# Mamba block: later z-half input projections, and the SiLU of z moved into the tile's own scan with separate semaphores for the two gates

A Trainium2 kernel in raw Bass, reviewed for correctness before it was run.

## The reference

~~~python
import numpy as np
import jax
import jax.numpy as jnp
def _softmax(x, axis=-1):
    return jax.nn.softmax(x, axis=axis)
def _gelu(x):
    return jax.nn.gelu(x, approximate=True)
def _silu(x):
    return jax.nn.silu(x)
def _sigmoid(x):
    return jax.nn.sigmoid(x)
def _layernorm(x, axis=-1, eps=1e-05):
    m = jnp.mean(x, axis=axis, keepdims=True)
    v = jnp.var(x, axis=axis, keepdims=True)
    return (x - m) / jnp.sqrt(v + eps)
def _scatter_add(tgt, idx, src, axis=0):
    return tgt.at[idx].add(src)
def _segment_sum(src, seg, n):
    return jax.ops.segment_sum(src, seg, n)
kernel_name = 'mk_seq_postln_d1_jaxref_r4_fc0ddc'
def setup_inputs(seed: int=0):
    np.random.seed(seed)
    _w = jnp.asarray
    def _L0_attn_setup():
        import jax, jax.numpy as jnp
        import numpy as np
        D_MODEL, D_STATE, D_CONV, D_INNER = (256, 16, 4, 512)
        BATCH, SEQ = (2, 512)
        key = jax.random.key(seed)
        ks = jax.random.split(key, 12)
        s = 0.02
        inp = {'x': jax.random.normal(ks[0], (BATCH, SEQ, D_MODEL), jnp.float32), 'W_in': jax.random.normal(ks[1], (D_MODEL, 2 * D_INNER), jnp.float32) * s, 'b_in': jnp.zeros((2 * D_INNER,), jnp.float32), 'conv_w': jax.random.normal(ks[2], (D_INNER, 1, D_CONV), jnp.float32) * s, 'conv_b': jnp.zeros((D_INNER,), jnp.float32), 'W_x': jax.random.normal(ks[3], (D_INNER, 2 * D_STATE), jnp.float32) * s, 'b_x': jnp.zeros((2 * D_STATE,), jnp.float32), 'W_dt': jax.random.normal(ks[4], (D_INNER, D_INNER), jnp.float32) * s, 'b_dt': jnp.zeros((D_INNER,), jnp.float32), 'A_log': jnp.log(jnp.tile(jnp.arange(1, D_STATE + 1, dtype=jnp.float32), (D_INNER, 1))), 'D': jnp.ones((D_INNER,), jnp.float32), 'W_out': jax.random.normal(ks[5], (D_INNER, D_MODEL), jnp.float32) * s, 'b_out': jnp.zeros((D_MODEL,), jnp.float32)}
        return inp
    _L0_attn_in = _L0_attn_setup()
    def _L0_ffn_setup():
        import jax, jax.numpy as jnp
        import numpy as np
        D_IN, D_HID = (256, 1024)
        def _ternary(key, shape):
            return jax.random.randint(key, shape, -1, 2).astype(jnp.float32)
        def _tlin(x, w, s):
            return jnp.einsum('bsi,oi->bso', x, w) * s
        key = jax.random.key(seed)
        ks = jax.random.split(key, 12)
        inv = lambda fan: 1.0 / np.sqrt(fan).astype(np.float32)
        return {'x': jax.random.normal(ks[0], (4, 512, D_IN), dtype=jnp.float32), 'w1_w': _ternary(ks[1], (D_HID, D_IN)), 'w1_s': jax.random.uniform(ks[2], (D_HID,), dtype=jnp.float32) * inv(D_IN), 'w2_w': _ternary(ks[3], (D_HID, D_IN)), 'w2_s': jax.random.uniform(ks[4], (D_HID,), dtype=jnp.float32) * inv(D_IN), 'h1_w': _ternary(ks[5], (D_HID, D_HID)), 'h1_s': jax.random.uniform(ks[6], (D_HID,), dtype=jnp.float32) * inv(D_HID), 'h2_w': _ternary(ks[7], (D_HID, D_HID)), 'h2_s': jax.random.uniform(ks[8], (D_HID,), dtype=jnp.float32) * inv(D_HID), 'w3_w': _ternary(ks[9], (D_IN, D_HID)), 'w3_s': jax.random.uniform(ks[10], (D_IN,), dtype=jnp.float32) * inv(D_HID)}
    _L0_ffn_in = _L0_ffn_setup()
    _d = {'L0_attn_x': _L0_attn_in['x'], 'L0_attn_W_in': _L0_attn_in['W_in'], 'L0_attn_b_in': _L0_attn_in['b_in'], 'L0_attn_conv_w': _L0_attn_in['conv_w'], 'L0_attn_conv_b': _L0_attn_in['conv_b'], 'L0_attn_W_x': _L0_attn_in['W_x'], 'L0_attn_b_x': _L0_attn_in['b_x'], 'L0_attn_W_dt': _L0_attn_in['W_dt'], 'L0_attn_b_dt': _L0_attn_in['b_dt'], 'L0_attn_A_log': _L0_attn_in['A_log'], 'L0_attn_D': _L0_attn_in['D'], 'L0_attn_W_out': _L0_attn_in['W_out'], 'L0_attn_b_out': _L0_attn_in['b_out'], 'L0_ffn_w1_w': _L0_ffn_in['w1_w'], 'L0_ffn_w1_s': _L0_ffn_in['w1_s'], 'L0_ffn_w2_w': _L0_ffn_in['w2_w'], 'L0_ffn_w2_s': _L0_ffn_in['w2_s'], 'L0_ffn_h1_w': _L0_ffn_in['h1_w'], 'L0_ffn_h1_s': _L0_ffn_in['h1_s'], 'L0_ffn_h2_w': _L0_ffn_in['h2_w'], 'L0_ffn_h2_s': _L0_ffn_in['h2_s'], 'L0_ffn_w3_w': _L0_ffn_in['w3_w'], 'L0_ffn_w3_s': _L0_ffn_in['w3_s']}
    _x0 = _d['L0_attn_x']
    _d['L0_attn_x'] = jax.random.normal(jax.random.fold_in(jax.random.key(seed), 1), (2, 4096, 256), dtype=_x0.dtype)
    del _x0
    return _d
def reference(L0_attn_x, L0_attn_W_in, L0_attn_b_in, L0_attn_conv_w, L0_attn_conv_b, L0_attn_W_x, L0_attn_b_x, L0_attn_W_dt, L0_attn_b_dt, L0_attn_A_log, L0_attn_D, L0_attn_W_out, L0_attn_b_out, L0_ffn_w1_w, L0_ffn_w1_s, L0_ffn_w2_w, L0_ffn_w2_s, L0_ffn_h1_w, L0_ffn_h1_s, L0_ffn_h2_w, L0_ffn_h2_s, L0_ffn_w3_w, L0_ffn_w3_s):
    def _L0_attn_ref(x, W_in, b_in, conv_w, conv_b, W_x, b_x, W_dt, b_dt, A_log, D, W_out, b_out):
        import jax, jax.numpy as jnp
        import numpy as np
        D_MODEL, D_STATE, D_CONV, D_INNER = (256, 16, 4, 512)
        BATCH, SEQ = (2, 512)
        d_inner, d_state = A_log.shape
        d_conv = conv_w.shape[-1]
        bsz, seq_len, _ = x.shape
        xz = x @ W_in + b_in
        xh, z = jnp.split(xz, 2, axis=-1)
        xc = jnp.transpose(xh, (0, 2, 1))
        xc = jax.lax.conv_general_dilated(xc, conv_w, window_strides=(1,), padding=[(d_conv - 1, 0)], dimension_numbers=('NCH', 'OIH', 'NCH'), feature_group_count=d_inner)
        xc = xc + conv_b[None, :, None]
        xh = jax.nn.silu(jnp.transpose(xc, (0, 2, 1)))
        A = -jnp.exp(A_log)
        x_dbl = xh @ W_x + b_x
        Bmat = x_dbl[..., d_state:]
        delta = jax.nn.softplus(xh @ W_dt + b_dt)
        def step(h, inp):
            d_t, b_t, u_t = inp
            dA = jnp.exp(d_t[:, :, None] * A)
            dBu = d_t[:, :, None] * b_t[:, None, :] * u_t[:, :, None]
            h = dA * h + dBu
            return (h, h.sum(-1))
        h0 = jnp.zeros((bsz, d_inner, d_state), x.dtype)
        _, ys = jax.lax.scan(step, h0, (jnp.swapaxes(delta, 0, 1), jnp.swapaxes(Bmat, 0, 1), jnp.swapaxes(xh, 0, 1)))
        y = jnp.swapaxes(ys, 0, 1) + xh * D
        y = y * jax.nn.silu(z)
        return y @ W_out + b_out
    def _L0_ffn_ref(x, w1_w, w1_s, w2_w, w2_s, h1_w, h1_s, h2_w, h2_s, w3_w, w3_s):
        import jax, jax.numpy as jnp
        import numpy as np
        D_IN, D_HID = (256, 1024)
        def _ternary(key, shape):
            return jax.random.randint(key, shape, -1, 2).astype(jnp.float32)
        def _tlin(x, w, s):
            return jnp.einsum('bsi,oi->bso', x, w) * s
        h = jax.nn.silu(_tlin(x, w1_w, w1_s)) * _tlin(x, w2_w, w2_s)
        h = jax.nn.gelu(_tlin(h, h1_w, h1_s), approximate=False)
        h = jax.nn.gelu(_tlin(h, h2_w, h2_s), approximate=False)
        return _tlin(h, w3_w, w3_s)
    x = L0_attn_x
    x = _layernorm(x + _L0_attn_ref(x, L0_attn_W_in, L0_attn_b_in, L0_attn_conv_w, L0_attn_conv_b, L0_attn_W_x, L0_attn_b_x, L0_attn_W_dt, L0_attn_b_dt, L0_attn_A_log, L0_attn_D, L0_attn_W_out, L0_attn_b_out), axis=-1)
    x = _layernorm(x + _L0_ffn_ref(x, L0_ffn_w1_w, L0_ffn_w1_s, L0_ffn_w2_w, L0_ffn_w2_s, L0_ffn_h1_w, L0_ffn_h1_s, L0_ffn_h2_w, L0_ffn_h2_s, L0_ffn_w3_w, L0_ffn_w3_s), axis=-1)
    return x
_drawn_inputs = setup_inputs
def setup_inputs(seed=0):
    import zlib
    import numpy as np
    out = dict(_drawn_inputs(seed))
    spreads = {'L0_attn_b_in': (0.0, 0.8),
     'L0_attn_conv_b': (0.0, 0.8),
     'L0_attn_b_x': (0.0, 0.8),
     'L0_attn_b_dt': (0.0, 0.8),
     'L0_attn_D': (1.0, 0.6),
     'L0_attn_b_out': (0.0, 0.8)}
    factors = {'L0_attn_W_in': 8.0,
     'L0_attn_conv_w': 8.0,
     'L0_attn_W_x': 8.0,
     'L0_attn_W_dt': 8.0,
     'L0_attn_A_log': 8.0,
     'L0_attn_W_out': 8.0,
     'L0_ffn_w1_w': 8.0,
     'L0_ffn_w1_s': 8.0,
     'L0_ffn_w2_w': 8.0,
     'L0_ffn_w2_s': 8.0,
     'L0_ffn_h1_w': 8.0,
     'L0_ffn_h1_s': 8.0,
     'L0_ffn_h2_w': 8.0,
     'L0_ffn_h2_s': 8.0,
     'L0_ffn_w3_w': 8.0,
     'L0_ffn_w3_s': 8.0}
    for name, (base, spread) in spreads.items():
        noise = np.random.default_rng([zlib.crc32(name.encode()), seed]).standard_normal(out[name].shape)
        drawn = base * np.exp(spread * noise) if base else spread * noise
        out[name] = jnp.asarray(drawn.astype(out[name].dtype))
    for name, factor in factors.items():
        out[name] = (out[name] * factor).astype(out[name].dtype)
    return out
~~~

## The kernel before

This version passed the check below.

Parts that the change does not touch are left out, as marked.

~~~python
from contextlib import ExitStack
import concourse.bass as bass
from concourse import mybir
F32 = mybir.dt.float32
F32R = mybir.dt.float32r
ALU = mybir.AluOpType
ACT = mybir.ActivationFunctionType
P = 128
T = 512
TB = T // P
LN_EPS = 1e-5
EXP_LN = "natural_log_exp_and_others"
def mamba_block(nc, w, x, x1, b_scratch):
    NBATCH, SEQ, DM = x.shape
    DI, NS = w["A_log"].shape
    NTAP = w["conv_w"].shape[2]
    G = DI // P
    KM = DM // P
    Q = 4
    NQ = NS // Q
    STEPS = NQ * G
    S = SEQ // T
    NPROJ = 2 * G
    NFRONT = KM + NPROJ + 1 + G
    FB = 3
    DVE_HALVES = (1, 2, 4, 5, 6, 8, 11, 13)
    POOL_HALVES = ()
    HALVES = tuple(sorted(DVE_HALVES + POOL_HALVES))
    PROJ_STEPS = (1, 2, 5, 6)
    TAP_STEP = 3
    CONV_STEP = 4
    SILU_STEP = 8
    B_STEP = 9
    DT_STEP = 11
    Y_GROUPS = 2
    OUT_STEPS = (3, 4)
    RES_STEPS = (4, 5)
    NORM_STEP = 7
    ROOT_STEP = 8
    SCALE_STEP = 9
    X_STEP = 10
    assert NBATCH == 2 and NFRONT % FB == 0 and STEPS == 16 and len(HALVES) % 2 == 0 and NPROJ == 2 * len(PROJ_STEPS)
    ctx = ExitStack()
    with ctx:
        def sb(name, shape, dt=F32):
            return ctx.enter_context(nc.sbuf_tensor(name, shape, dt))
        def sem(name):
            return ctx.enter_context(nc.semaphore(name))
        w_in = sb("w_in", [P, KM, 2 * DI])
        w_dt = sb("w_dt", [P, G, DI])
        w_b = sb("w_b", [P, G, NS])
        w_out = sb("w_out", [P, G, DM])
        b_in = sb("b_in", [P, NPROJ])
        conv_w = sb("conv_w", [P, G, NTAP])
        conv_b = sb("conv_b", [P, G])
        b_dt = sb("b_dt", [P, G])
        d_skip = sb("d_skip", [P, G])
        b_b = sb("b_b", [NS, 1])
        b_out = sb("b_out", [P, DM])
        a_log = sb("a_log", [P, G, NS])
        a_neg = sb("a_neg", [P, G, NS])
        ident = sb("ident", [P, P])
        x_tok = sb("x_tok", [P, 2, TB, DM])
        xT = sb("xT", [P, KM, T])
        xh_pad = sb("xh_pad", [P, G, NTAP - 1 + T])
        carry = sb("carry", [P, 2, G, NTAP - 1])
        u = sb("u", [P, 2, G, T])
        zs = sb("zs", [P, 2, G, T])
        dt_raw = sb("dt_raw", [P, T])
        dt_exp = sb("dt_exp", [P, T])
        dt_ln = sb("dt_ln", [P, T])
        dt_tmp = sb("dt_tmp", [P, T])
        delta = sb("delta", [P, 2, G, T])
        du = sb("du", [P, 2, G, T])
        b_rows = xT[0:NS, 0, :]
        b_all = sb("b_all", [P, NS, T])
        decay = sb("decay", [P, 2, Q, T])
        drive = sb("drive", [P, 2, Q, T])
        h = sb("h", [P, 2, Q, T])
        pairs = sb("pairs", [P, 2, Q // 2, T])
        state = sb("state", [P, 2, G, NS])
        r = sb("r", [P, TB, DM])
        stats = sb("stats", [P, TB, 6])
        mv = sb("mv", [P, TB, 2])
        rs = sb("rs", [P, 4, TB])
        ysum = [ctx.enter_context(nc.psum_tensor(f"ysum{g}", [P, T], F32)) for g in range(G)]
        front = [ctx.enter_context(nc.psum_tensor(f"front{i}", [P, T], F32)) for i in range(FB)]
        attn = ctx.enter_context(nc.psum_tensor("attn", [P, 2, DM], F32))
        weights_in = sem("weights_in")
        ident_zero = sem("ident_zero")
        ident_ready = sem("ident_ready")
        a_ready = sem("a_ready")
        a_exp = sem("a_exp")
        x_loaded = [sem(f"x_loaded{b}") for b in range(2)]
        front_full = sem("front_full")
        front_evac = sem("front_evac")
        first_tap = sem("first_tap")
        conv_done = sem("conv_done")
        carried = sem("carried")
        gates = sem("gates")
        act_chain = sem("act_chain")
        dve_chain = sem("dve_chain")
        delta_done = sem("delta_done")
        du_done = sem("du_done")
        b_stored = sem("b_stored")
        b_loaded = [sem(f"b_loaded{q}") for q in range(NQ)]
        decay_done = sem("decay_done")
        drive_done = sem("drive_done")
        scanned = sem("scanned")
        saved = sem("saved")
        h_summed = sem("h_summed")
        dve_halved = sem("dve_halved")
        pool_halved = sem("pool_halved")
        y_done = sem("y_done")
        y_evac = sem("y_evac")
        attn_full = sem("attn_full")
        x_used = sem("x_used")
        residual = sem("residual")
        rs_ln = sem("rs_ln")
        var_ready = sem("var_ready")
        x1_ready = sem("x1_ready")
        x1_stored = sem("x1_stored")
        sp_passed = sem("sp_passed")
        dve_passed = sem("dve_passed")
        SOFT = 4
        block = ctx.enter_context(nc.Block())
        weight_loads = [
            (w_in[:], w["W_in"].rearrange("(k p) n -> p k n", p=P)),
            (w_dt[:], w["W_dt"].rearrange("(k p) n -> p k n", p=P)),
            (w_b[:], w["W_x"].rearrange("(k p) n -> p k n", p=P)[:, :, NS:2 * NS]),
            (w_out[:], w["W_out"].rearrange("(k p) n -> p k n", p=P)),
            (b_in[:], w["b_in"].rearrange("(k p) -> p k", p=P)),
            (conv_w[:], w["conv_w"].rearrange("(k p) o t -> p k (o t)", p=P)),
            (conv_b[:], w["conv_b"].rearrange("(k p) -> p k", p=P)),
            (b_dt[:], w["b_dt"].rearrange("(k p) -> p k", p=P)),
            (d_skip[:], w["D"].rearrange("(k p) -> p k", p=P)),
            (b_b[:], w["b_x"].rearrange("(n o) -> n o", o=1)[NS:2 * NS, :]),
            (b_out[:], w["b_out"].rearrange("(o n) -> o n", o=1).broadcast_to([P, DM])),
            (a_log[:], w["A_log"].rearrange("(k p) n -> p k n", p=P)),
        ]
        WEIGHTS = 16 * len(weight_loads)
# ... lines 142 to 149 left out
        def is_first(s, b):
            return isinstance(s, int) and s == 0 and b == 0
        def wait_halved(eng, n, i):
            steps, halved = (DVE_HALVES, dve_halved) if i in DVE_HALVES else (POOL_HALVES, pool_halved)
# ... lines 154 to 158 left out
        def halve(eng, i):
            slot = HALVES.index(i) % 2
            return eng.tensor_tensor(pairs[:, slot], h[:, i % 2, 0:Q // 2, :], h[:, i % 2, Q // 2:Q, :], ALU.add)
        def is_last(s, b):
            return isinstance(s, int) and s == S - 1 and b == 1
        def wait(eng, semaphore, value):
            if not (isinstance(value, int) and value <= 0):
                eng.wait_ge(semaphore, value)
        @block.sync
        def _(sp):
# ... lines 169 to 173 left out
            def move_b(n, between=lambda: None):
                for q in range(NQ):
                    wait(sp, b_loaded[q], 16 * n)
                wait(sp, front_evac, NFRONT * n + KM + NPROJ + 1)
                sp.dma_start(b_scratch, b_rows).then_inc(b_stored, 16)
                wait(sp, b_stored, 16 * n + 16)
# ... lines 180 to 195 left out
            def tile(s, b):
                n = 2 * s + b
                if not is_first(s, b):
                    store_x1(s if b == 1 else s - 1, 1 - b, n - 1)
                if is_last(s, b):
                    return
                def next_x():
                    if not (isinstance(s, int) and s == S - 1):
                        wait(sp, x_used, n + 1)
                        sp.sem_inc(sp_passed, 1)
                        load_x(s + 1, b)
                move_b(n + 1, next_x)
            for_tiles(sp, tile)
            store_x1(S - 1, 1, 2 * S - 1)
            sp.wait_ge(x1_stored, 16 * 2 * S)
        @block.gpsimd
        def _(pool):
            nc.gpsimd.memset(ident[:], 0.0).then_inc(ident_zero, 1)
            pool.wait_ge(ident_zero, 1)
            nc.gpsimd.affine_select(out=ident[:], in_=ident[:], compare_op=ALU.not_equal, fill=1.0,
                                    base=0, pattern=[[-1, P]], channel_multiplier=1).then_inc(ident_ready, 1)
            def tile(s, b):
                n = 2 * s + b
                for q in range(NQ):
                    pool.wait_ge(b_loaded[q], 16 * n + 16)
                    for g in range(G):
                        i = q * G + g
                        if q == 0:
                            pool.wait_ge(du_done, G * n + g + 1)
                        for k in range(0, Q, 2):
                            wait(pool, scanned, Q * (STEPS * n + i - 2) + k + 2)
                            nc.gpsimd.tensor_tensor(
                                drive[:, i % 2, k:k + 2], b_all[:, q * Q + k:q * Q + k + 2, :],
                                du[:, b, g:g + 1, :].broadcast_to([P, 2, T]), ALU.mult
                            ).then_inc(drive_done, 1)
            for_tiles(pool, tile)
        @block.scalar
        def _(act):
            act.wait_ge(weights_in, WEIGHTS)
            act.preload_act_table_set(EXP_LN)
            nc.scalar.activation(a_neg[:], a_log[:], ACT.Exp).then_inc(a_exp, 1)
            def evacuate(n, i, dst, bias=None):
                act.wait_ge(front_full, NFRONT * n + i + 1)
                rows = dst.shape[0]
                if bias is None:
                    nc.scalar.copy(dst, front[i % FB][:rows, :]).then_inc(front_evac, 1)
                else:
                    nc.scalar.activation(dst, front[i % FB][:rows, :], ACT.Identity, bias=bias
                                         ).then_inc(front_evac, 1)
            def front_part(n, b, i, half):
                if i == 0:
                    wait(act, b_stored, 16 * n)
                    evacuate(n, half, xT[:, half, :])
                elif i in PROJ_STEPS:
                    first = 2 * PROJ_STEPS.index(i)
                    if first == G:
                        wait(act, attn_full, 2 * (n - 1))
                    j = first + half
                    if j < G:
                        if j == 0:
                            wait(act, conv_done, G * n)
                        evacuate(n, KM + j, xh_pad[:, j, NTAP - 1:], b_in[:, j:j + 1])
                    else:
                        evacuate(n, KM + j, zs[:, b, j - G, :], b_in[:, j:j + 1])
                elif i in (TAP_STEP, TAP_STEP + 1):
                    g = 2 * (i - TAP_STEP) + half
                    act.wait_ge(front_evac, NFRONT * n + KM + g + 1)
                    act.wait_ge(carried, 2 * n + 2)
                    wait(act, y_done, G * (n - 1))
                    nc.scalar.activation(u[:, b, g, :], xh_pad[:, g, 0:T], ACT.Identity,
                                         bias=conv_b[:, g:g + 1], scale=conv_w[:, g, 0:1]
                                         ).then_inc(first_tap, 1)
                elif i == SILU_STEP and half == 1:
                    act.wait_ge(front_evac, NFRONT * n + KM + NPROJ)
                    nc.scalar.activation(zs[:, b], zs[:, b], ACT.Silu).then_inc(gates, 1)
                    act.wait_ge(conv_done, G * n + G)
                    nc.scalar.activation(u[:, b], u[:, b], ACT.Silu).then_inc(gates, 1)
                    act.preload_act_table_set(EXP_LN)
                elif i == B_STEP and half == 1:
                    evacuate(n, KM + NPROJ, b_rows, b_b[:])
                elif DT_STEP <= i < DT_STEP + G and half == 1:
                    g = i - DT_STEP
                    wait(act, delta_done, G * n + g)
                    evacuate(n, KM + NPROJ + 1 + g, dt_raw[:], b_dt[:, g:g + 1])
                    act.wait_ge(front_evac, NFRONT * n + KM + NPROJ + 2 + g)
                    link = SOFT * (G * n + g)
                    nc.scalar.activation(dt_ln[:], dt_raw[:], ACT.Abs).then_inc(act_chain, 1)
                    act.wait_ge(act_chain, link + 1)
                    nc.scalar.activation(dt_exp[:], dt_ln[:], ACT.Exp, scale=-1.0).then_inc(act_chain, 1)
                    act.wait_ge(act_chain, link + 2)
                    nc.scalar.activation(dt_tmp[:], dt_exp[:], ACT.Identity, bias=1.0).then_inc(act_chain, 1)
                    nc.scalar.activation(dt_ln[:], dt_exp[:], ACT.Ln, bias=1.0).then_inc(act_chain, 1)
            for i in range(STEPS):
                for half in range(2):
                    front_part(0, 0, i, half)
            def tail_part(n, i):
                if i == ROOT_STEP:
                    act.wait_ge(var_ready, n + 1)
                    nc.scalar.activation(rs[:, 1], rs[:, 0], ACT.Ln).then_inc(rs_ln, 1)
                    act.wait_ge(rs_ln, 2 * n + 1)
                    nc.scalar.activation(rs[:, 2], rs[:, 1], ACT.Exp, scale=-0.5).then_inc(rs_ln, 1)
            def tile(s, b):
                n = 2 * s + b
                for q in range(NQ):
                    for g in range(G):
                        i = q * G + g
                        if q == 0:
                            act.wait_ge(delta_done, G * n + g + 1)
                        wait(act, scanned, Q * (STEPS * n + i - 1))
                        if is_first(s, b) and i == 0:
                            act.wait_ge(a_ready, 1)
                        for k in range(Q):
                            st = q * Q + k
                            nc.scalar.activation(decay[:, i % 2, k], delta[:, b, g, :], ACT.Exp,
                                                 scale=a_neg[:, g, st:st + 1]).then_inc(decay_done, 1)
                            if k % 2 == 1 and i >= 1 and not is_last(s, b):
                                front_part(n + 1, 1 - b, i - 1, k // 2)
                        if not is_first(s, b):
                            tail_part(n - 1, i)
                if not is_last(s, b):
                    for half in range(2):
                        front_part(n + 1, 1 - b, STEPS - 1, half)
            for_tiles(act, tile)
            tail_part(2 * S - 1, ROOT_STEP)
        @block.tensor
        def _(pe):
            def free_bank(n, i):
                wait(pe, front_evac, NFRONT * n + i - FB + 1)
            def front_part(n, b, i, s_next):
                if i == 0:
                    pe.wait_ge(x_loaded[b], 16 * s_next + 16)
                    for k in range(KM):
                        free_bank(n, k)
                        for c in range(TB):
                            mm = nc.tensor.transpose(front[k % FB][:, c * P:(c + 1) * P],
                                                     x_tok[:, b, c, k * P:(k + 1) * P], ident[:])
                        mm.then_inc(front_full, 1)
                elif i in PROJ_STEPS:
                    if i == 1:
                        pe.wait_ge(front_evac, NFRONT * n + KM)
                    first = 2 * PROJ_STEPS.index(i)
                    for j in range(first, first + 2):
                        free_bank(n, KM + j)
                        for k in range(KM):
                            mm = nc.tensor.matmul(front[(KM + j) % FB][:], w_in[:, k, j * P:(j + 1) * P],
                                                  xT[:, k, :], start=(k == 0), stop=(k == KM - 1))
                        mm.then_inc(front_full, 1)
                elif i == B_STEP:
                    pe.wait_ge(gates, 2 * n + 2)
                    m = KM + NPROJ
                    free_bank(n, m)
                    for k in range(G):
                        mm = nc.tensor.matmul(front[m % FB][:NS, :], w_b[:, k, :], u[:, b, k, :],
                                              start=(k == 0), stop=(k == G - 1))
                    mm.then_inc(front_full, 1)
                elif DT_STEP <= i < DT_STEP + G:
                    g = i - DT_STEP
                    m = KM + NPROJ + 1 + g
                    free_bank(n, m)
                    for k in range(G):
                        mm = nc.tensor.matmul(front[m % FB][:], w_dt[:, k, g * P:(g + 1) * P], u[:, b, k, :],
                                              start=(k == 0), stop=(k == G - 1))
                    mm.then_inc(front_full, 1)
            def tail_part(n, b, i):
                if i in OUT_STEPS:
                    half = OUT_STEPS.index(i)
                    pe.wait_ge(y_done, G * n + G)
                    wait(pe, residual, 2 * n + half)
                    for c in range(2):
                        tb = 2 * half + c
                        for k in range(G):
                            mm = nc.tensor.matmul(attn[:, c, :], zs[:, b, k, tb * P:(tb + 1) * P], w_out[:, k, :],
                                                  start=(k == 0), stop=(k == G - 1))
                    mm.then_inc(attn_full, 1)
            pe.wait_ge(weights_in, WEIGHTS)
            pe.wait_ge(ident_ready, 1)
            for i in range(STEPS):
                front_part(0, 0, i, 0)
            def tile(s, b):
                n = 2 * s + b
                for q in range(NQ):
                    for g in range(G):
                        i = q * G + g
                        if not is_last(s, b):
                            front_part(n + 1, 1 - b, i, s + b)
                        if i in HALVES:
                            wait_halved(pe, n, i)
                            states = [pairs[:, HALVES.index(i) % 2, k, :] for k in range(Q // 2)]
                        else:
                            pe.wait_ge(scanned, Q * (STEPS * n + i + 1))
                            states = [h[:, i % 2, k, :] for k in range(Q)]
                        if q == 0:
                            wait(pe, y_evac, G * (n - 1) + g + 1)
                        for k, hk in enumerate(states):
                            mm = nc.tensor.matmul(ysum[g][:], ident[:], hk, start=(q == 0 and k == 0),
                                                  stop=(q == NQ - 1 and k == len(states) - 1))
                        mm.then_inc(h_summed, 1)
                        if not is_first(s, b):
                            tail_part(n - 1, 1 - b, i)
            for_tiles(pe, tile)
            for i in OUT_STEPS:
                tail_part(2 * S - 1, 1, i)
        @block.vector
        def _(dve):
# ... lines 400 to 403 left out
            nc.vector.tensor_scalar(a_neg[:], a_neg[:], -1.0, None, ALU.mult).then_inc(a_ready, 1)
            def front_part(n, b, i, chain):
                if i == 0:
                    dve.wait_ge(carried, 2 * n + 1)
                    wait(dve, conv_done, G * n)
                    nc.vector.tensor_copy(xh_pad[:, :, 0:NTAP - 1], carry[:, b]).then_inc(carried, 1)
                if CONV_STEP <= i < CONV_STEP + G:
                    g = i - CONV_STEP
                    dve.wait_ge(first_tap, G * n + g + 1)
                    for t in range(1, NTAP):
                        if t > 1:
                            chain[0] += 1
                            dve.wait_ge(dve_chain, chain[0])
                        last = nc.vector.scalar_tensor_tensor(
                            u[:, b, g, :], xh_pad[:, g, t:t + T], conv_w[:, g, t:t + 1], u[:, b, g, :],
                            ALU.mult, ALU.add)
                        last.then_inc(conv_done if t == NTAP - 1 else dve_chain, 1)
                    if g == G - 1:
                        nc.vector.tensor_copy(carry[:, b], xh_pad[:, :, T:T + NTAP - 1]).then_inc(carried, 1)
                if DT_STEP + 1 <= i < DT_STEP + 1 + G:
                    g = i - DT_STEP - 1
                    dve.wait_ge(act_chain, SOFT * (G * n + g) + SOFT)
                    nc.vector.scalar_tensor_tensor(dt_exp[:], dt_tmp[:], -1.0, dt_exp[:],
                                                   ALU.add, ALU.subtract).then_inc(dve_chain, 1)
                    nc.vector.scalar_tensor_tensor(dt_ln[:], dt_raw[:], 0.0, dt_ln[:],
                                                   ALU.max, ALU.add).then_inc(dve_chain, 1)
                    chain[0] += 2
                    dve.wait_ge(dve_chain, chain[0])
                    nc.vector.tensor_tensor(delta[:, b, g, :], dt_ln[:], dt_exp[:], ALU.subtract
                                            ).then_inc(delta_done, 1)
                    dve.wait_ge(delta_done, G * n + g + 1)
                    nc.vector.tensor_tensor(du[:, b, g, :], delta[:, b, g, :], u[:, b, g, :], ALU.mult
                                            ).then_inc(du_done, 1)
            def tail_part(n, b, i, chain):
                for g in range(Y_GROUPS * i, min(Y_GROUPS * (i + 1), G)):
                    dve.wait_ge(h_summed, STEPS * n + STEPS)
                    nc.vector.scalar_tensor_tensor(u[:, b, g, :], u[:, b, g, :], d_skip[:, g:g + 1], ysum[g][:],
                                                   ALU.mult, ALU.add).then_inc(y_evac, 1)
                    dve.wait_ge(y_evac, G * n + g + 1)
                    nc.vector.tensor_tensor(zs[:, b, g, :], u[:, b, g, :], zs[:, b, g, :], ALU.mult).then_inc(y_done, 1)
                if i in RES_STEPS:
                    half = RES_STEPS.index(i)
                    dve.wait_ge(attn_full, 2 * n + half + 1)
                    dve.wait_ge(x_used, n + 1)
                    part = r[:, 2 * half:2 * half + 2, :]
                    nc.vector.tensor_tensor(part, attn[:], part, ALU.add).then_inc(residual, 1)
                if i == NORM_STEP:
                    dve.wait_ge(residual, 2 * n + 2)
                    for c in range(TB):
                        nc.vector.bn_stats(stats[:, c], r[:, c]).then_inc(dve_chain, 1)
                    chain[0] += TB
                    dve.wait_ge(dve_chain, chain[0])
                    dve.sem_inc(dve_passed, 1)
                    for c in range(TB):
                        nc.vector.bn_aggr(mv[:, c], stats[:, c]).then_inc(dve_chain, 1)
                    chain[0] += TB
                    dve.wait_ge(dve_chain, chain[0])
                    nc.vector.tensor_scalar(rs[:, 0], mv[:, :, 1], LN_EPS, None, ALU.add).then_inc(var_ready, 1)
                if i == SCALE_STEP:
                    dve.wait_ge(rs_ln, 2 * n + 2)
                    nc.vector.tensor_tensor(rs[:, 1], rs[:, 2], rs[:, 2], ALU.mult).then_inc(dve_chain, 1)
                    chain[0] += 1
                    dve.wait_ge(dve_chain, chain[0])
                    nc.vector.tensor_tensor(rs[:, 1], rs[:, 1], rs[:, 0], ALU.mult).then_inc(dve_chain, 1)
                    chain[0] += 1
                    dve.wait_ge(dve_chain, chain[0])
                    nc.vector.tensor_scalar(rs[:, 1], rs[:, 1], -0.5, 1.5, ALU.mult, ALU.add).then_inc(dve_chain, 1)
                    chain[0] += 1
                    dve.wait_ge(dve_chain, chain[0])
                    nc.vector.tensor_tensor(rs[:, 3], rs[:, 1], rs[:, 2], ALU.mult).then_inc(dve_chain, 1)
                    chain[0] += 1
                    dve.wait_ge(dve_chain, chain[0])
                    for c in range(TB):
                        nc.vector.tensor_scalar(r[:, c], r[:, c], mv[:, c, 0:1], rs[:, 3, c:c + 1],
                                                ALU.subtract, ALU.mult).then_inc(x1_ready, 1)
            FRONT_LINKS = G * (NTAP - 2) + 2 * G
            TAIL_LINKS = 2 * TB + 4
            chain = [0]
            for i in range(STEPS):
                front_part(0, 0, i, chain)
            assert chain[0] == FRONT_LINKS
            def tile(s, b):
# ... lines 486 to 488 left out
                for q in range(NQ):
                    for g in range(G):
# ... lines 491 to 494 left out
                        else:
                            wait(dve, h_summed, STEPS * m + before + 1)
                        if q == 0 and g == 0:
                            dve.wait_ge(saved, 1 + STEPS * (n - 1) if not is_first(s, b) else 1)
                        for k in range(Q):
                            st = q * Q + k
# ... lines 501 to 509 left out
                        if i in DVE_HALVES:
                            wait_pair_slot(dve, n, i)
                            halve(nc.vector, i).then_inc(dve_halved, 1)
                        if not is_first(s, b):
                            tail_part(n - 1, 1 - b, i, chain)
                        if not is_last(s, b):
                            front_part(n + 1, 1 - b, i, chain)
                        if i == X_STEP:
# ... lines 518 to 525 left out
def ffn_block(nc, w, x1, out):
    NBATCH, SEQ, DM = x1.shape
    H = w["h1_w"].shape[0]
    KM = DM // P
    KH = H // P
    S = SEQ // T
    NT = NBATCH * S
    SET = 4
    STAGES = 6
    RAW = 4
    HALF = KH // 2
    OUT = HALF + 4
    NSETS = OUT + 1
    assert NSETS % 2 == 1 and HALF == SET and TB == 4 and KM == 2
    shapes = (("w1_w", KM, H), ("w2_w", KM, H), ("h1_w", KH, H), ("h2_w", KH, H), ("w3_w", KH, DM))
    pieces = [(name, o, kb) for name, kb, n_out in shapes for o in range(n_out // P)]
    TURNS = sum((kb + SET - 1) // SET for _, _, kb in pieces)
    ctx = ExitStack()
    with ctx:
        def sb(name, shape, dt=F32, stack=ctx):
            return stack.enter_context(nc.sbuf_tensor(name, shape, dt))
        def sem(name):
            return ctx.enter_context(nc.semaphore(name))
# ... lines 549 to 578 left out
        bank = [ctx.enter_context(nc.psum_tensor(f"bank{i}", [P, T], F32)) for i in range(2 * SET)]
# ... lines 580 to 617 left out
        def wait(eng, semaphore, value):
            if not (isinstance(value, int) and value <= 0):
                eng.wait_ge(semaphore, value)
        def for_tiles(eng, body):
# ... lines 622 to 626 left out
            for b in range(2):
                body(S - 1, b)
        def is_last(s, b):
            return isinstance(s, int) and s == S - 1 and b == 1
        def banks(i, b):
            h = (i + b) % 2
# ... lines 633 to 680 left out
        def _(sp):
# ... lines 682 to 687 left out
            def program(m, q, parts):
# ... lines 689 to 691 left out
                def tile(s, b):
# ... lines 693 to 695 left out
                    sp.dma_start(out[b, bass.ds(s * T, T), :].rearrange("(c p) d -> p c d", p=P), r[:]
                                 ).then_inc(q.y_stored, 16)
                    if not (isinstance(s, int) and s == S - 1):
                        load_x(s + 1, b)
                load_x(0, 0)
# ... lines 701 to 711 left out
        def _(pe):
            pe.wait_ge(ident_ready, 1)
            pe_weights(split, sems_split)
            pe.wait_ge(ones_ready, 1)
            pe.wait_ge(counted, 1)
            nc.tensor.matmul(bank[0][0:1, 0:1], differ_all[:], ones[:], start=True, stop=True
                             ).then_inc(count_full, 1)
            def program(m, q, parts):
                GATE_SETS = range(HALF)
                def free_set(n, i):
                    before, tile = (i - 2, n) if i >= 2 else (i - 2 + NSETS, n - 1)
                    if before in GATE_SETS:
                        wait(pe, q.dve_evac, (HALF + 1) * tile + before + 1)
                    elif before == OUT:
                        wait(pe, q.dve_evac, (HALF + 1) * tile + HALF + 1)
                    else:
                        wait(pe, q.act_evac, 4 * tile + before - HALF + 1)
                def product(dst, lhs, rhs, k, last_k):
                    for v in range(parts):
                        mm = nc.tensor.matmul(dst, lhs(v), rhs(v), start=(k == 0 and v == 0),
                                              stop=(k == last_k and v == parts - 1))
                    return mm
                def turn_x(b, s, target):
                    pe.wait_ge(q.x_loaded[b], 16 * s + 16)
                    for k in range(KM):
                        for c in range(TB):
# ... lines 738 to 740 left out
                if parts == 1:
                    pe.wait_ge(q.kept, TURNS)
                turn_x(0, 0, banks(OUT, 1)[2:4])
                def tile(s, b):
                    n = 2 * s + b
                    pe.wait_ge(q.xT_ready, KM * n + KM)
                    for i in range(HALF):
                        free_set(n, i)
# ... lines 749 to 768 left out
                    free_set(n, OUT)
                    if not is_last(s, b):
                        turn_x(1 - b, s + b, banks(OUT, b)[2:4])
                    for k in range(KH):
                        block_ready(n, 2, k)
                        for c in range(TB):
                            for v in range(parts):
                                mm = nc.tensor.matmul(
                                    banks(OUT, b)[c // 2][:, (c % 2) * DM:(c % 2 + 1) * DM],
                                    m["a"][:, v, k, c * P:(c + 1) * P], m["w3_w"][:, k, :],
                                    start=(k == 0 and v == 0 and c % 2 == 0),
                                    stop=(k == KH - 1 and v == parts - 1), skip_group_check=True)
                    mm.then_inc(q.set_full, 1)
                def block_ready(n, layer, k):
                    if parts == 2:
                        pe.wait_ge(q.high, 3 * KH * n + KH * layer + k + 1)
                        pe.wait_ge(q.low, 3 * KH * n + KH * layer + k + 1)
                    elif layer == 0:
                        pe.wait_ge(q.gated, KH * n + k + 1)
                    else:
                        pe.wait_ge(q.raw, 2 * KH * n + KH * (layer - 1) + k + 1)
                for_tiles(pe, tile)
            by_mode(pe, program)
        @block.scalar
        def _(act):
            act_weights(split, sems_split)
            act.wait_ge(scales_in, 16 * 5)
            def program(m, q, parts):
                def tile(s, b):
# ... lines 798 to 801 left out
                    for i in range(HALF):
                        act.wait_ge(q.set_full, NSETS * n + i + 1)
                        for j in range(2):
                            o = 2 * i + j
                            wait(act, q.gated, KH * n + o - 1)
                            nc.scalar.activation(gate[:, j], banks(i, b)[2 * j][:], ACT.Silu,
                                                 scale=s1[:, o:o + 1]).then_inc(q.gate_ready, 1)
                        if parts == 2 and i > 0:
                            for j in range(2):
                                gate_high(2 * i - 2 + j)
# ... lines 812 to 839 left out
        def _(dve):
# ... lines 841 to 854 left out
            def program(m, q, parts):
                LINKS = 2 * TB + 1
# ... lines 857 to 872 left out
                def tile(s, b):
# ... lines 874 to 877 left out
                    for i in range(HALF):
# ... lines 879 to 888 left out
                        dve.sem_inc(q.dve_evac, 1)
                        if parts == 2 and i > 0:
                            for j in range(2):
                                gate_low(2 * i - 2 + j)
                    if parts == 2:
                        for o in range(KH - 2, KH):
                            gate_low(o)
                        for layer, dst in ((1, "b"), (2, "a")):
                            for o in range(KH):
                                if layer == 2 and o == SET and not is_last(s, b):
                                    x_parts(n + 1, banks(OUT, b)[2:4])
                                dve.wait_ge(q.raw, 2 * KH * n + KH * (layer - 1) + o + 1)
                                dve.wait_ge(q.high, 3 * KH * n + KH * layer + o + 1)
                                low(n, layer, o, m[dst])
                    elif not is_last(s, b):
                        x_parts(n + 1, banks(OUT, b)[2:4])
                    link = LINKS * n
# ... lines 906 to 912 left out
                    dve.wait_ge(q.o_scaled, TB // 2 * n + TB // 2)
                    if not is_last(s, b):
                        dve.wait_ge(q.xT_ready, KM * n + 2 * KM)
                    dve.sem_inc(q.dve_evac, 1)
# ... lines 917 to 936 left out
def build(nc, ins, out):
    x = ins["L0_attn_x"]
    NBATCH, SEQ, DM = x.shape
    NS = ins["L0_attn_A_log"].shape[1]
    x1 = nc.dram_tensor("x1_scratch", (NBATCH, SEQ, DM), F32).ap()
    b_scratch = nc.dram_tensor("b_scratch", (NS, T), F32).ap()
    mamba_block(nc, {k[len("L0_attn_"):]: v for k, v in ins.items() if "attn" in k}, x, x1, b_scratch)
    ffn_block(nc, {k[len("L0_ffn_"):]: v for k, v in ins.items() if "ffn" in k}, x1, out)
_OUT = ((2, 4096, 256), "float32")
def kernel(**inputs):
# ... lines 947 to 952 left out
    for name in inputs:
        a = _np.ascontiguousarray(inputs[name])
        arrays[f"in_{name}"] = a
        ins[name] = nc.dram_tensor(f"in_{name}", a.shape, _mybir.dt.from_np(a.dtype), kind="ExternalInput").ap()
    out = nc.dram_tensor("out_0", _OUT[0], _mybir.dt.from_np(_np.dtype(_OUT[1])), kind="ExternalOutput").ap()
# ... lines 958 to 961 left out
~~~

## The change

The z half of the input projection is not needed until the tail of its tile, so its four matmul groups move from steps 5 and 6 to steps 7 and 8, leaving the convolution path less crowded. The SiLU of z is deferred by one tile: `gate_z(n - 1, 1 - b)` runs beside the SiLU of the next tile's `u`, so both share one table switch, and the last tile calls `gate_z` itself. The single `gates` semaphore splits into `u_gated`, which releases the B and delta projections on TensorE, and `z_gated`, which releases the y gating on VectorE.

~~~diff
--- before.py
+++ after.py
@@ -25,9 +25,9 @@
     FB = 3
     DVE_HALVES = (1, 2, 4, 5, 6, 8, 11, 13)
     POOL_HALVES = ()
     HALVES = tuple(sorted(DVE_HALVES + POOL_HALVES))
-    PROJ_STEPS = (1, 2, 5, 6)
+    PROJ_STEPS = (1, 2, 7, 8)
     TAP_STEP = 3
     CONV_STEP = 4
     SILU_STEP = 8
     B_STEP = 9
@@ -96,9 +96,10 @@
         front_evac = sem("front_evac")
         first_tap = sem("first_tap")
         conv_done = sem("conv_done")
         carried = sem("carried")
-        gates = sem("gates")
+        u_gated = sem("u_gated")
+        z_gated = sem("z_gated")
         act_chain = sem("act_chain")
         dve_chain = sem("dve_chain")
         delta_done = sem("delta_done")
         du_done = sem("du_done")
@@ -241,8 +242,11 @@
                     nc.scalar.copy(dst, front[i % FB][:rows, :]).then_inc(front_evac, 1)
                 else:
                     nc.scalar.activation(dst, front[i % FB][:rows, :], ACT.Identity, bias=bias
                                          ).then_inc(front_evac, 1)
+            def gate_z(n, b):
+                act.wait_ge(front_evac, NFRONT * n + KM + NPROJ)
+                nc.scalar.activation(zs[:, b], zs[:, b], ACT.Silu).then_inc(z_gated, 1)
             def front_part(n, b, i, half):
                 if i == 0:
                     wait(act, b_stored, 16 * n)
                     evacuate(n, half, xT[:, half, :])
@@ -265,12 +269,12 @@
                     nc.scalar.activation(u[:, b, g, :], xh_pad[:, g, 0:T], ACT.Identity,
                                          bias=conv_b[:, g:g + 1], scale=conv_w[:, g, 0:1]
                                          ).then_inc(first_tap, 1)
                 elif i == SILU_STEP and half == 1:
-                    act.wait_ge(front_evac, NFRONT * n + KM + NPROJ)
-                    nc.scalar.activation(zs[:, b], zs[:, b], ACT.Silu).then_inc(gates, 1)
                     act.wait_ge(conv_done, G * n + G)
-                    nc.scalar.activation(u[:, b], u[:, b], ACT.Silu).then_inc(gates, 1)
+                    nc.scalar.activation(u[:, b], u[:, b], ACT.Silu).then_inc(u_gated, 1)
+                    if not (isinstance(n, int) and n == 0):
+                        gate_z(n - 1, 1 - b)
                     act.preload_act_table_set(EXP_LN)
                 elif i == B_STEP and half == 1:
                     evacuate(n, KM + NPROJ, b_rows, b_b[:])
                 elif DT_STEP <= i < DT_STEP + G and half == 1:
@@ -309,8 +313,11 @@
                             nc.scalar.activation(decay[:, i % 2, k], delta[:, b, g, :], ACT.Exp,
                                                  scale=a_neg[:, g, st:st + 1]).then_inc(decay_done, 1)
                             if k % 2 == 1 and i >= 1 and not is_last(s, b):
                                 front_part(n + 1, 1 - b, i - 1, k // 2)
+                        if is_last(s, b) and i == SILU_STEP + 1:
+                            gate_z(n, b)
+                            act.preload_act_table_set(EXP_LN)
                         if not is_first(s, b):
                             tail_part(n - 1, i)
                 if not is_last(s, b):
                     for half in range(2):
@@ -340,9 +347,9 @@
                             mm = nc.tensor.matmul(front[(KM + j) % FB][:], w_in[:, k, j * P:(j + 1) * P],
                                                   xT[:, k, :], start=(k == 0), stop=(k == KM - 1))
                         mm.then_inc(front_full, 1)
                 elif i == B_STEP:
-                    pe.wait_ge(gates, 2 * n + 2)
+                    pe.wait_ge(u_gated, n + 1)
                     m = KM + NPROJ
                     free_bank(n, m)
                     for k in range(G):
                         mm = nc.tensor.matmul(front[m % FB][:NS, :], w_b[:, k, :], u[:, b, k, :],
@@ -439,8 +446,9 @@
                     dve.wait_ge(h_summed, STEPS * n + STEPS)
                     nc.vector.scalar_tensor_tensor(u[:, b, g, :], u[:, b, g, :], d_skip[:, g:g + 1], ysum[g][:],
                                                    ALU.mult, ALU.add).then_inc(y_evac, 1)
                     dve.wait_ge(y_evac, G * n + g + 1)
+                    dve.wait_ge(z_gated, n + 1)
                     nc.vector.tensor_tensor(zs[:, b, g, :], u[:, b, g, :], zs[:, b, g, :], ALU.mult).then_inc(y_done, 1)
                 if i in RES_STEPS:
                     half = RES_STEPS.index(i)
                     dve.wait_ge(attn_full, 2 * n + half + 1)
~~~

## The check

The check is the build for the chip, then a run in the instruction-level simulator with its race detector on. The run must end, and the outputs must be finite and agree with the reference within bounds. The ways it can end:

A. it passes
B. a data race: two accesses to the same memory (SBUF, PSUM or DRAM) that nothing orders, a PSUM bank conflict among them
C. a semaphore race: a wait that different increments can meet, or an increment or clear that is not ordered with a wait and can change what the wait sees
D. deadlock or hang: instructions wait on each other for ever, whether the build finds the cycle, the simulator stops, or the run times out
E. NaN or inf turns up in an output or on the way
F. wrong values: finite, but they differ from the reference by more than the check allows
G. a read of memory that was never written or still holds another tile's data, or an access out of bounds
H. the build refuses the kernel: no space, an operand or instruction that the hardware rules do not allow, or a check of the builder such as low-precision accumulation
I. the chip stops the program with an error

## The review, before the run

Constants: P = 128, G = 4, KM = 2, NPROJ = 8, NFRONT = 15, FB = 3, STEPS = 16.

**Dispatch of steps on ScalarE (least trusted).** `front_part` is one if/elif chain. Its arms come in this order: `if i == 0`, `elif i in PROJ_STEPS`, `elif i in (TAP_STEP, TAP_STEP + 1)`, `elif i == SILU_STEP and half == 1`, `elif i == B_STEP and half == 1`, and the DT arm.

The old `PROJ_STEPS = (1, 2, 5, 6)` shared no value with the later arms. The new tuple is `(1, 2, 7, 8)`, while `SILU_STEP = 8` is unchanged. For i = 8, both halves now take the projection arm and evacuate j = 6 and j = 7. The SILU arm cannot be reached for any i.

That arm holds the only `.then_inc(u_gated, 1)`. It also holds the only `gate_z` call for every tile except the last.

**Consequence in the prologue, n = 0.**
- TensorE fills two transposes, then eight projection groups over steps 1, 2, 7 and 8, so `front_full` reaches 10.
- At step 9 it executes `pe.wait_ge(u_gated, n + 1)`, which is a wait for 1. Nothing ever increments `u_gated`, so TensorE stops.
- ScalarE evacuates ten fronts, so `front_evac` = 10. At step 9, half 1, `evacuate(0, 10, b_rows, ...)` waits for `front_full` >= 11 and stops.
- VectorE finishes the four convolutions (`conv_done` = 4). At step 12 it waits for `act_chain` >= 4, which stays 0.
- The sync engine's `move_b` for tile 0 waits for `front_evac` >= 0 + 2 + 8 + 1 = 11 and has 10.
- GpSimd waits for `b_loaded[0]` >= 16, which needs that move.

All five engines are then blocked before the first scan step. No other path sets `u_gated`: the extra call for the last tile raises only `z_gated` and lies far beyond this point.

**Does something else fail first?**
- Front banks: TensorE and ScalarE still walk front indices 0 to 14 in the same order. `free_bank` waits for `front_evac` >= i - 2 with three banks, so nothing is overwritten early.
- `first == G` still holds at i = 7 (index 2, first = 4), so the `attn_full` wait guarding reuse of `zs[:, b]` is kept. Its value is 2(n - 1), which covers tile n - 2.
- `xh_pad`, `carry` and the taps keep their steps and waits. The conv still starts after `first_tap`, and `carried` is unchanged.
- Before the stall, `u` is written only by the taps and the conv chain. `zs` is written only by the four evacuations into separate slices. No unordered access appears in this stretch.
- Shapes, dtypes and SBUF use do not change. One semaphore is added net. The assert `NPROJ == 2 * len(PROJ_STEPS)` still holds at 8 = 8, and no assert compares the step constants with one another.

**The gating scheme, supposing the SILU arm were reached.**
- `gate_z(n, b)` would run in tile n at step 9. `front_evac` >= 15n + 10 was met a tile earlier.
- `z_gated` would be n + 1 after tile n, matching `dve.wait_ge(z_gated, n + 1)` in the tail that runs in tile n + 1.
- The next evacuation into the same `zs` half is behind `attn_full`, which follows `y_done`.
- `is_last` calls `gate_z` once at i = 9, so the total is one increment per tile.
- Numerics would be unchanged, since the same SiLU is applied to the same data.

The deferral is sound. The collision of step 8 is the fault: the evacuation and the SiLU share a step number in an exclusive chain.

Chances: A 2%, B 1%, C 1%, D 93%, E 0.5%, F 1%, G 0.5%, H 1%, I 0%.

Forecast: D.

## The result

The version deadlocked.

~~~text
DeadlockException: Deadlock detected!
simulate(): machine quiescent with 23 timeline(s) still parked — deadlock:
  core 0 I-1048: parked on SemWait { wait: SyncWait { sync_type: semaphore, id: 107, ant_name: Some("front_full"), wait_mode: sem_ge_imm, wait_value: Some(11), wait_reg: None }, receive_overhead_ns: 8 }
  core 0 I-1050: parked on DeviceAcquire { device: Engine { engine: Activation, component: WAIT_STAGE }, role: OTHER, parts: DeviceParts { mask: 65535, mode: 0 } }
  core 0 I-1052: parked on DeviceAcquire { device: Engine { engine: Activation, component: WAIT_STAGE }, role: OTHER, parts: DeviceParts { mask: 65535, mode: 0 } }
  core 0 I-1054: parked on DeviceAcquire { device: Engine { engine: Activation, component: WAIT_STAGE }, role: OTHER, parts: DeviceParts { mask: 65535, mode: 0 } }
  core 0 I-1056: parked on DeviceAcquire { device: Engine { engine: Activation, component: WAIT_STAGE }, role: OTHER, parts: DeviceParts { mask: 65535, mode: 0 } }
  core 0 I-1057: parked on DeviceAcquire { device: Engine { engine: Activation, component: WAIT_STAGE }, role: OTHER, parts: DeviceParts { mask: 65535, mode: 0 } }
  core 0 I-1059: parked on DeviceAcquire { device: Engine { engine: Activation, component: WAIT_STAGE }, role: OTHER, parts: DeviceParts { mask: 65535, mode: 0 } }
  core 0 I-2366: parked on SemWait { wait: SyncWait { sync_type: semaphore, id: 112, ant_name: Some("u_gated"), wait_mode: sem_ge_imm, wait_value: Some(1), wait_reg: None }, receive_overhead_ns: 12 }
  core 0 I-292: parked on SemWait { wait: SyncWait { sync_type: semaphore, id: 119, ant_name: Some("b_loaded0"), wait_mode: sem_ge_imm, wait_value: Some(16), wait_reg: None }, receive_overhead_ns: 8 }
  core 0 I-3478: parked on SemWait { wait: SyncWait { sync_type: semaphore, id: 114, ant_name: Some("act_chain"), wait_mode: sem_ge_imm, wait_value: Some(4), wait_reg: None }, receive_overhead_ns: 7 }
  core 0 I-3479: parked on DeviceAcquire { device: Engine { engine: DVE, component: WAIT_STAGE }, role: OTHER, parts: DeviceParts { mask: 65535, mode: 0 } }
  core 0 I-3481: parked on DeviceAcquire { device: Engine { engine: DVE, component: WAIT_STAGE }, role: OTHER, parts: DeviceParts { mask: 65535, mode: 0 } }
  core 0 I-3483: parked on DeviceAcquire { device: Engine { engine: DVE, component: WAIT_STAGE }, role: OTHER, parts: DeviceParts { mask: 65535, mode: 0 } }
  core 0 I-3485: parked on DeviceAcquire { device: Engine { engine: DVE, component: WAIT_STAGE }, role: OTHER, parts: DeviceParts { mask: 65535, mode: 0 } }
[cut]
~~~

## The repair

A later version passed the same check. Against the failing version:

~~~diff
--- before.py
+++ after.py
@@ -263,19 +263,19 @@
                         evacuate(n, KM + j, zs[:, b, j - G, :], b_in[:, j:j + 1])
                 elif i in (TAP_STEP, TAP_STEP + 1):
                     g = 2 * (i - TAP_STEP) + half
                     act.wait_ge(front_evac, NFRONT * n + KM + g + 1)
                     act.wait_ge(carried, 2 * n + 2)
                     wait(act, y_done, G * (n - 1))
                     nc.scalar.activation(u[:, b, g, :], xh_pad[:, g, 0:T], ACT.Identity,
                                          bias=conv_b[:, g:g + 1], scale=conv_w[:, g, 0:1]
                                          ).then_inc(first_tap, 1)
-                elif i == SILU_STEP and half == 1:
+                if i == SILU_STEP and half == 1:
                     act.wait_ge(conv_done, G * n + G)
                     nc.scalar.activation(u[:, b], u[:, b], ACT.Silu).then_inc(u_gated, 1)
                     if not (isinstance(n, int) and n == 0):
                         gate_z(n - 1, 1 - b)
                     act.preload_act_table_set(EXP_LN)
                 elif i == B_STEP and half == 1:
                     evacuate(n, KM + NPROJ, b_rows, b_b[:])
                 elif DT_STEP <= i < DT_STEP + G and half == 1:
                     g = i - DT_STEP
~~~

## Why

**The fault.** The change sets `PROJ_STEPS = (1, 2, 7, 8)` and leaves `SILU_STEP = 8`. In ScalarE's `front_part` both numbers are tested in one exclusive chain, where `elif i in PROJ_STEPS:` stands above `elif i == SILU_STEP and half == 1:`. With the old tuple `(1, 2, 5, 6)` no step matched both arms.

At i = 8 the projection arm now matches for both halves, and the SiLU arm is never emitted for any tile. That arm holds the only `.then_inc(u_gated, 1)`. It also holds the call `gate_z(n - 1, 1 - b)`, which serves every tile but the last.

**How the message comes about.** The stop is in the prologue, where n = 0.

- In code order ScalarE's evacuations are two of transposes, eight of projections at steps 1, 2, 7 and 8, then `evacuate(n, KM + NPROJ, b_rows, b_b[:])` at step 9. That last call waits for `NFRONT * n + i + 1` = 0 + 10 + 1 = 11. I-1048 is parked on `front_full` >= 11, and no other pair of n and i gives 11.
- Code order on TensorE is fills 1 to 10, then at step 9 `pe.wait_ge(u_gated, n + 1)`, then the B matmuls that raise `front_full` to 11. I-2366 is parked on `u_gated` >= 1.
- The increment for which TensorE waits should stand on ScalarE at step 8, before I-1048's wait, but the built program does not contain it. So ScalarE waits for TensorE, and TensorE waits for an increment that does not exist.

The rest follows from this.

- VectorE waits at step 12 for `SOFT * (G * n + g) + SOFT` = 4. The `act_chain` increments come after ScalarE's step 9, and I-3478 is parked there.
- GpSimd waits for `b_loaded[0]` >= 16 (I-292). The sync engine's B transfer must first see `front_evac` >= 2 + 8 + 1 = 11, and only ten evacuations happened.
- The entries parked on `WAIT_STAGE` are instructions queued behind the stopped ones on ScalarE and VectorE.

**The repair.** One line changes: the SiLU arm's `elif` becomes `if`, which starts a second chain. At i = 8, half 1, ScalarE now evacuates j = 7, and then waits for `conv_done`, applies SiLU to `u`, calls `gate_z` unless n is 0, and reloads the table.

The second chain tests only steps 8, 9 and 11 to 14. Of these only step 8 also matches an arm of the first chain, so no other step gains or loses work.

This cures the cause, because the missing increments of `u_gated` and `z_gated` are emitted again. No wait was weakened.

**What had nothing to do with it.** The split of `gates` into two semaphores, the new `dve.wait_ge(z_gated, n + 1)`, the extra `gate_z` for the last tile and the deferral of the z gate by one tile all remain in the version that passed. TensorE's chain has no such collision, since it has no arm for step 8 besides the projections.

Moving `SILU_STEP` to a step of its own would also separate the arms, but not every free step would do: at step 10 ScalarE would still wait at step 9 for the B matmuls, which wait for `u_gated`. No such version was run.

**What is not settled.** The tool text is cut, so the sync engine's own wait is not printed, and its call for tile 0 is in lines left out. The prologue stop hides whether the failing version would have had a second fault later. The passing repair shows none in the code that both versions share.

## On a chip

Yes, the same program should hang on a chip, because TensorE waits for `u_gated` to reach 1 and no instruction in the program increments it. This rests on the code, and the Trainium skill's page "Debugging Trainium Hangs" lists unsatisfiable semaphore waits as a cause of kernel hangs. No run on a chip is shown.

## The review in hindsight

The review named the cause and chose the right letter. The step that decided it was listing the arms of ScalarE's `front_part` in order and putting the new tuple beside the unchanged constant: "For i = 8, both halves now take the projection arm". It then searched for every increment of `u_gated` and found only the one inside the dead arm.

The counts it gave match the tool text: `front_full` 11, `u_gated` 1, `act_chain` 4 and `b_loaded[0]` 16. Its judgement that "The deferral is sound" agrees with the repair, which keeps the deferral whole.

One claim goes slightly beyond what can be checked. The statement about the sync engine's move for tile 0 has the right value, 11, by the formula in `move_b`, but the call for that tile is in lines left out and the printed message is cut before any such entry. The forecast does not depend on it.

## What to carry to other kernels

When a schedule is a set of step constants tested in one if/elif chain, check every changed constant against all the arms, since at a step that two arms share the later arm is silently skipped. Do this separately for each engine, because here TensorE's chain was free of the collision and ScalarE's was not. For each semaphore that is waited on, find an increment in an arm that is actually reached. Here the arm that was never emitted raised no build error, and it showed in the simulator as a wait that nothing could meet.
